# A change to a kernel

A Trainium2 kernel in Tile for eight cores. Each change is traced through the code before it is run; then its result is given, and at the end why.

## The inputs

From the reference program:

~~~python
kernel_name = 'mk_adj_resnorm_d4_adj_256_d4dc5c'
~~~

The reference program's inputs, by name, type and shape, before any split over the cores:

~~~text
x: bfloat16 [4096, 256]
adj: bfloat16 [4096, 4096]
L0_gnn_Wqkv: bfloat16 [256, 768]
L0_gnn_bqkv: bfloat16 [768]
L0_gnn_Wout: bfloat16 [256, 256]
L0_gnn_bout: bfloat16 [256]
L0_gnn_graph_bias: bfloat16 [1, 1, 1]
L1_gnn_W: bfloat16 [256, 256]
L1_gnn_a: bfloat16 [512]
L2_gnn_W: bfloat16 [256, 256]
L2_gnn_b: bfloat16 [256]
L3_gnn_W: bfloat16 [256, 256]
~~~

## The kernel

This version passes the check below.

~~~python
from concourse import bass, mybir, masks
BF = mybir.dt.bfloat16
F32 = mybir.dt.float32
I32 = mybir.dt.int32
ALU = mybir.AluOpType
ACTF = mybir.ActivationFunctionType
AX = mybir.AxisListType
EPS = 1e-5
D_LO, D_HI = 1e-25, 1e30
AB_HI = 30.0
T = 4
R = 8
KV = 516
GROUP = [list(range(R))]
def input_shard_spec():
    return {"adj": (("core_a", "core_b", "hbm"), None)}
def kernel(tc, ins, outs):
    nc = tc.nc
    pid = nc.sync.partition_id()
    pidv = nc.vector.partition_id()
    out = outs[0]
    with tc.sbuf_pool(name="keep", bufs=1) as keep, tc.sbuf_pool(name="work", bufs=2) as work:
        ET = mybir.EngineType
        early = tc.manual_schedule(engines={ET.PE, ET.Activation, ET.DVE, ET.Pool, ET.SP})
        early.__enter__()
        nc.scalar.preload_act_table_set("natural_log_exp_and_others")
        xo = keep.tile([128, T, 256], BF, name="xo")
        nc.sync.dma_start(out=xo[:], in_=ins["x"][bass.ds(pid * 512, 512), :].rearrange("(t p) d -> p t d", p=128))
        wqkv = keep.tile([128, 2, 768], BF, name="wqkv")
        bqk = keep.tile([128, 4], BF, name="bqk")
        bvr = keep.tile([1, 256], BF, name="bvr")
        gb = keep.tile([128, 1], BF, name="gb")
        ident = keep.tile([128, 128], BF, name="ident")
        qblk = keep.tile([128, 2, T, 2, 128], BF, name="qblk")
        a12 = keep.tile([128, 2, 2], BF, name="a12")
        a12s = keep.tile([128, 4], BF, name="a12s")
        bias0 = keep.tile([128, 256], BF, name="bias0")
        bias2 = keep.tile([128, 256], BF, name="bias2")
        wout = keep.tile([128, 2, 256], BF, name="wout")
        w1 = keep.tile([128, 2, 260], BF, name="w1")
        w2n = keep.tile([128, 2, 256], BF, name="w2n")
        w3 = keep.tile([128, 2, 256], BF, name="w3")
        eps = keep.tile([128, 1], F32, name="eps")
        nc.vector.memset(eps[:], EPS)
        onesc = keep.tile([128, 1], BF, name="onesc")
        nc.vector.memset(onesc[:], 1.0)
        onesr = keep.tile([1, 128], BF, name="onesr")
        nc.vector.memset(onesr[:], 1.0)
        bqkf = keep.tile([128, 4], F32, name="bqkf")
        gbf = keep.tile([128, 1], F32, name="gbf")
        adjT = [keep.tile([128, R, 512], BF, name=f"adjT{t}") for t in range(T)]
        kvs_all = keep.tile([128, T, KV], BF, name="kvs")
        kvs = [kvs_all[:, t, :] for t in range(T)]
        kva = [keep.tile([128, R, KV], BF, name=f"kva{t}") for t in range(T)]
        s1 = [keep.tile([128, 259], BF, name=f"s1_{t}") for t in range(T)]
        e1 = [keep.tile([128, R, 260], BF, name=f"e1_{t}") for t in range(T)]
        s2 = [keep.tile([128, 258], BF, name=f"s2_{t}") for t in range(T)]
        s3 = [keep.tile([128, 256], BF, name=f"s3_{t}") for t in range(T)]
        s4 = [keep.tile([128, 256], BF, name=f"s4_{t}") for t in range(T)]
        cb = keep.tile([128, 512], F32, name="cb")
        eb = keep.tile([128, 512], BF, name="eb")
        xb = keep.tile([128, T, 256], F32, name="xb")
        xn = keep.tile([128, T, 256], BF, name="xn")
        x2p = keep.tile([128, T, 256], F32, name="x2p")
        deg = keep.tile([128, T], F32, name="deg")
        dinv = keep.tile([128, T], F32, name="dinv")
        dinv2 = keep.tile([128, T], F32, name="dinv2")
        av = keep.tile([128, T], F32, name="av")
        w2T = keep.tile([128, 2, 256], BF, name="w2T")
        wa1r = keep.tile([128, 2, 2, 128], BF, name="wa1r")
        bad = keep.tile([128, T], F32, name="bad")
        flag = keep.tile([1, 1], I32, name="flag")
        shared = [a[:] for g in (kva, e1) for a in g]
        adjq = ins["adj"].rearrange("(q p) c -> q p c", p=128)
        outv = out[:, :].rearrange("(r t p) f -> t p r f", r=R, p=128)
        def gather(dst, src, cc, k):
            dst = dst[:, :, 0:src.shape[-1]]
            inc = cc.remote_dma_broadcast_einops(dst, src[:], remote_sem=cc.sems[k], repeat="R p f -> S p R f")
            cc.wait_inc(cc.sems[k], inc, acquire=[dst])
        def rsqrt(o, i, bias):
            nc.scalar.activation(o, i, ACTF.Ln, bias=bias)
            nc.scalar.activation(o, o, ACTF.Exp, scale=-0.5)
        def ln_tiles():
            return work.tile([128, 6], F32, name="st"), work.tile([128, 2], F32, name="mv"), work.tile([128, 1], F32, name="rs")
        def layernorm(src_ap, dst):
            st, mv, rs = ln_tiles()
            nc.vector.bn_stats(out=st[:], in_=src_ap)
            nc.vector.bn_aggr(out=mv[:], in_=st[:])
            rsqrt(rs[:], mv[:, 1:2], eps[:])
            nc.vector.tensor_scalar(out=dst, in0=src_ap, scalar1=mv[:, 0:1], scalar2=rs[:], op0=ALU.subtract, op1=ALU.mult)
        def transposed_stages(psum, src_bf):
            tp = psum.tile([128, 2, 128], BF, name="xtp", tag="ep", bufs=1)
            for k in range(2):
                nc.tensor.transpose(tp[:, k, :], src_bf[:, k * 128:(k + 1) * 128], ident[:])
            yield
            xt = work.tile([128, 2, 128], BF, name="xt")
            nc.scalar.copy(xt[:], tp[:])
            return xt
        def transposed(psum, src_bf, tag="ep"):
            tp = psum.tile([128, 2, 128], BF, name="xtp", tag=tag, bufs=2 if tag == "tp" else 1)
            for k in range(2):
                nc.tensor.transpose(tp[:, k, :], src_bf[:, k * 128:(k + 1) * 128], ident[:])
            xt = work.tile([128, 2, 128], BF, name="xt")
            nc.scalar.copy(xt[:], tp[:])
            return xt
        def accumulators(psa):
            return [psa.tile([128, 512], F32, name="accs", tag=f"accs{q}", bufs=1) for q in range(T)]
        def l0_head(acc, t, slow):
            a4 = acc[:, 0:260].rearrange("p (h c) -> p h c", h=4)
            den = work.tile([128, 4], F32, name="den")
            rc = work.tile([128, 4], F32, name="rc")
            nc.vector.reciprocal(rc[:], a4[:, :, 64])
            nc.vector.tensor_copy(den[:], a4[:, :, 64])
            if not slow:
                nc.vector.tensor_copy(deg[:, t:t + 1], acc[:, 260:261])
            o = work.tile([128, 4, 64], BF, name="o")
            nc.vector.tensor_tensor(out=o[:], in0=a4[:, :, 0:64], in1=rc[:].unsqueeze(2).to_broadcast([128, 4, 64]), op=ALU.mult)
            return den, o
        def l0_epilogue(ps, den, o, t, slow, cc):
            ot = yield from transposed_stages(ps, o[:].rearrange("p h c -> p (h c)"))
            yield
            py = ps.tile([128, 256], F32, name="py", tag="ep", bufs=1)
            for k in range(2):
                nc.tensor.matmul(py[:], lhsT=ot[:, k, :], rhs=wout[:, k, :], start=(k == 0), stop=(k == 1))
            yield
            y = work.tile([128, 256], F32, name="y")
            nc.vector.tensor_tensor(out=y[:], in0=py[:], in1=xb[:, t, :], op=ALU.add)
            yield
            st, mv, rs = ln_tiles()
            nc.vector.bn_stats(out=st[:], in_=y[:])
            nc.vector.bn_aggr(out=mv[:], in_=st[:])
            yield
            yield
            nc.scalar.activation(rs[:], mv[:, 1:2], ACTF.Ln, bias=eps[:])
            yield
            nc.scalar.activation(rs[:], rs[:], ACTF.Exp, scale=-0.5)
            yield
            nc.vector.tensor_scalar(out=xn[:, t, :], in0=y[:], scalar1=mv[:, 0:1], scalar2=rs[:], op0=ALU.subtract, op1=ALU.mult)
            yield
            yield
            x1T = yield from transposed_stages(ps, xn[:, t, :])
            yield
            pw = ps.tile([128, 386], F32, name="pw", tag="ep", bufs=1)
            for k in range(2):
                nc.tensor.matmul(pw[:, 0:258], lhsT=x1T[:, k, :], rhs=w1[:, k, 0:258], start=(k == 0), stop=False, skip_group_check=True)
            for k in range(2):
                nc.tensor.matmul(pw[:, 256:258], lhsT=x1T[:, k, :], rhs=w1[:, k, 258:260], start=False, stop=(k == 1), skip_group_check=True)
            if not slow:
                for k in range(2):
                    for x in range(2):
                        nc.tensor.matmul(pw[:, 258:386], lhsT=wa1r[:, k, x, :], rhs=x1T[:, k, :], start=False, stop=(k == 1 and x == 1), skip_group_check=True)
            yield
            c = slice(t * 128, (t + 1) * 128)
            if slow:
                nc.vector.tensor_copy(av[:, t:t + 1], pw[:, 256:257])
                nc.vector.tensor_copy(s1[t][:, 256:257], onesc[:])
                nc.vector.tensor_copy(s1[t][:, 257:258], pw[:, 257:258])
                nc.vector.tensor_copy(s1[t][:, 0:256], pw[:, 0:256])
            else:
                B = work.tile([128, 1], F32, name="B")
                nc.scalar.activation(B[:], pw[:, 257:258], ACTF.Exp)
                nc.scalar.activation(s1[t][:, 256:257], pw[:, 257:258], ACTF.Exp)
                nc.scalar.activation(eb[:, c], pw[:, 258:386], ACTF.Exp, scale=-0.8)
                nc.vector.tensor_copy(s1[t][:, 257:258], pw[:, 257:258])
                nc.vector.tensor_scalar(out=s1[t][:, 0:256], in0=pw[:, 0:256], scalar1=B[:], scalar2=None, op0=ALU.mult)
            nc.vector.tensor_tensor(out=s1[t][:, 258:259], in0=pw[:, 257:258], in1=s1[t][:, 257:258], op=ALU.subtract)
            gather(e1[t], s1[t], cc, 4 + t)
            if not slow:
                ok = work.tile([128, 6], F32, name="ok")
                nc.vector.tensor_scalar(out=cb[:, c], in0=pw[:, 258:386], scalar1=-0.8, scalar2=None, op0=ALU.mult)
                nc.vector.tensor_copy(ok[:, 4:6], pw[:, 256:258])
                yield
                nc.gpsimd.tensor_tensor(out=ok[:, 4:6], in0=ok[:, 4:6], in1=ok[:, 4:6], op=ALU.mult)
                nc.gpsimd.tensor_scalar(out=ok[:, 4:6], in0=ok[:, 4:6], scalar1=AB_HI * AB_HI, scalar2=None, op0=ALU.is_lt)
                hi = work.tile([128, 4], F32, name="hi")
                nc.gpsimd.tensor_scalar(out=hi[:], in0=den[:], scalar1=D_HI, scalar2=None, op0=ALU.is_lt)
                nc.gpsimd.tensor_scalar(out=ok[:, 0:4], in0=den[:], scalar1=D_LO, scalar2=None, op0=ALU.is_gt)
                nc.gpsimd.tensor_tensor(out=ok[:, 0:4], in0=ok[:, 0:4], in1=hi[:], op=ALU.mult)
                nc.gpsimd.tensor_tensor(out=ok[:, 0:2], in0=ok[:, 0:2], in1=ok[:, 2:4], op=ALU.mult)
                nc.gpsimd.tensor_tensor(out=ok[:, 0:2], in0=ok[:, 0:2], in1=ok[:, 4:6], op=ALU.mult)
                nc.gpsimd.tensor_tensor(out=ok[:, 0:1], in0=ok[:, 0:1], in1=ok[:, 1:2], op=ALU.mult)
                nc.gpsimd.tensor_scalar(out=bad[:, t:t + 1], in0=ok[:, 0:1], scalar1=-1.0, scalar2=1.0, op0=ALU.mult, op1=ALU.add)
            yield
        def l1_epilogue(ps, acc, t, cc):
            rc = work.tile([128, 1], F32, name="rc1")
            nc.vector.reciprocal(rc[:], acc[:, 256:257])
            y = work.tile([128, 256], F32, name="y")
            nc.vector.scalar_tensor_tensor(out=y[:], in0=acc[:, 0:256], scalar=rc[:], in1=xn[:, t, :], op0=ALU.mult, op1=ALU.add)
            st, mv, rs = ln_tiles()
            nc.vector.bn_stats(out=st[:], in_=y[:])
            nc.vector.bn_aggr(out=mv[:], in_=st[:])
            yield
            rsqrt(rs[:], mv[:, 1:2], eps[:])
            yield
            nc.vector.tensor_scalar(out=xn[:, t, :], in0=y[:], scalar1=mv[:, 0:1], scalar2=rs[:], op0=ALU.subtract, op1=ALU.mult)
            yield
            x2T = transposed(ps, xn[:, t, :], "tp")
            yield
            pz = ps.tile([128, 256], F32, name="pz", tag=("acc", "ep")[t % 2], bufs=1)
            for k in range(2):
                nc.tensor.matmul(pz[:], lhsT=x2T[:, k, :], rhs=w2T[:, k, :], start=(k == 0), stop=(k == 1))
            yield
            nc.vector.tensor_scalar(out=s2[t][:, 0:256], in0=pz[:], scalar1=dinv2[:, t:t + 1], scalar2=None, op0=ALU.mult)
            nc.gpsimd.tensor_copy(s2[t][:, 256:258], bad[:, t:t + 1].to_broadcast([128, 2]))
            gather(kva[t], s2[t], cc, 8 + t)
            nc.gpsimd.tensor_tensor(out=x2p[:, t, :], in0=xn[:, t, :], in1=bias2[:], op=ALU.add)
            yield
        def l2_epilogue(ps, acc, t, cc):
            y = work.tile([128, 256], F32, name="y")
            nc.vector.scalar_tensor_tensor(out=y[:], in0=acc[:, 0:256], scalar=dinv2[:, t:t + 1], in1=x2p[:, t, :], op0=ALU.mult, op1=ALU.add)
            st, mv, rs = ln_tiles()
            nc.vector.bn_stats(out=st[:], in_=y[:])
            nc.vector.bn_aggr(out=mv[:], in_=st[:])
            rsqrt(rs[:], mv[:, 1:2], eps[:])
            nc.vector.tensor_scalar(out=xn[:, t, :], in0=y[:], scalar1=mv[:, 0:1], scalar2=rs[:], op0=ALU.subtract, op1=ALU.mult)
            yield
            yield
            yield
            yield
            x3T = transposed(ps, xn[:, t, :], "tp")
            yield
            yield
            pz = ps.tile([128, 256], F32, name="pz", tag=("acc", "ep")[t % 2], bufs=1)
            for k in range(2):
                nc.tensor.matmul(pz[:], lhsT=x3T[:, k, :], rhs=w3[:, k, :], start=(k == 0), stop=(k == 1))
            nc.vector.tensor_scalar(out=s3[t][:], in0=pz[:], scalar1=dinv[:, t:t + 1], scalar2=None, op0=ALU.mult)
            gather(e1[t], s3[t], cc, 12 + t)
            yield
        def l3_epilogue(ps, acc, t, cc):
            hr = work.tile([128, 256], F32, name="hr")
            nc.scalar.activation(hr[:], acc[:, 0:256], ACTF.Relu, scale=dinv[:, t:t + 1])
            y = work.tile([128, 256], F32, name="y")
            nc.vector.tensor_tensor(out=y[:], in0=hr[:], in1=xn[:, t, :], op=ALU.add)
            layernorm(y[:], s4[t][:])
            gather(kva[t], s4[t], cc, 16 + t)
            nc.sync.dma_start(out=outv[t], in_=kva[t][:, :, 0:256])
            yield
        def propagate(ps, psa, src, epilogue, cc, active, advance, middle=None):
            acc = accumulators(psa)
            def part(t, q, last=False):
                for r in range(R):
                    nc.tensor.matmul(acc[q][:, 0:256], lhsT=adjT[t][:, r, q * 128:(q + 1) * 128], rhs=src[t][:, r, 0:256], start=(t == 0 and r == 0), stop=(t == T - 1 and r == R - 1))
                    if r % 4 == 3:
                        advance()
            for t, q in ((0, 0), (0, 1), (1, 0), (1, 1), (0, 2), (0, 3)):
                part(t, q)
            if middle:
                middle()
            for q in range(T):
                if q >= 2:
                    part(1, q)
                for t in range(2, T):
                    part(t, q)
                active.append(epilogue(ps, acc[q], q, cc))
        def sum_flags(ps):
            pfl = ps.tile([1, R], F32, name="pfl", tag="ep", bufs=1)
            for t in range(T):
                nc.tensor.matmul(pfl[:], lhsT=onesc[:], rhs=kva[t][:, :, 256], start=(t == 0), stop=(t == T - 1))
            fl = work.tile([1, 1], F32, name="fl")
            nc.vector.tensor_reduce(out=fl[:], in_=pfl[:], op=ALU.add, axis=AX.X)
            nc.vector.tensor_copy(flag[:], fl[:])
        def tail_layers(ps, psa, cc, active, advance, middle=None):
            propagate(ps, psa, kva, l2_epilogue, cc, active, advance)
            propagate(ps, psa, e1, l3_epilogue, cc, active, advance, middle)
            while active:
                advance()
        def slow_path():
            with (tc.psum_pool(name="ps", bufs=2) as ps, tc.psum_pool(name="psa", bufs=1) as psa,
                  tc.sbuf_pool(name="slow", bufs=1) as sl,
                  tc.collective(replica_groups=GROUP, shared_outs=shared, sems=20) as cc):
                na = sl.tile([128, R, T, 128], BF, name="na")
                mk = sl.tile([128, R, T, 128], BF, name="mk")
                s = sl.tile([128, T, R, 128], F32, name="s")
                p = sl.tile([128, T, R, 128], BF, name="p")
                ones = sl.tile([128, 128], BF, name="ones")
                nc.vector.memset(ones[:], 1.0)
                def chunks():
                    for t in range(T):
                        for g in (0, 4):
                            yield t, g, s[:, t, g:g + 4, :], na[:, g:g + 4, t, :], mk[:, g:g + 4, t, :]
                def masked(sc, mc, big):
                    pen = sl.tile([128, 4, 128], F32, name="pen", bufs=2)
                    nc.vector.tensor_scalar(out=pen[:], in0=mc, scalar1=big, scalar2=-big, op0=ALU.mult, op1=ALU.add)
                    nc.vector.tensor_tensor(out=sc, in0=sc, in1=mc, op=ALU.mult)
                    nc.vector.tensor_tensor(out=sc, in0=sc, in1=pen[:], op=ALU.add)
                def softmax_sum(acc_ap, rhs):
                    m = sl.tile([128, 1], F32, name="m")
                    flat = s[:].rearrange("p t r c -> p (t r c)")
                    nc.vector.tensor_reduce(out=m[:], in_=flat, op=ALU.max, axis=AX.X)
                    nm = sl.tile([128, 1], F32, name="nm")
                    nc.vector.tensor_scalar(out=nm[:], in0=m[:], scalar1=-1.0, scalar2=None, op0=ALU.mult)
                    for t in range(T):
                        nc.scalar.activation(p[:, t], s[:, t], ACTF.Exp, bias=nm[:])
                    for t in range(T):
                        tp = ps.tile([128, R, 128], BF, name="ptp", tag="tp")
                        for r in range(R):
                            nc.tensor.transpose(tp[:, r, :], p[:, t, r, :], ident[:])
                        pT = sl.tile([128, R, 128], BF, name="pT", bufs=2)
                        nc.vector.tensor_copy(pT[:], tp[:])
                        for r in range(R):
                            nc.tensor.matmul(acc_ap, lhsT=pT[:, r, :], rhs=rhs(t, r), start=(t == 0 and r == 0), stop=(t == T - 1 and r == R - 1), skip_group_check=True)
                def drain(gen):
                    for _ in gen:
                        pass
                for t in range(T):
                    gather(kva[t], kvs[t], cc, t)
                for q in range(T):
                    nc.sync.dma_start(out=na[:].rearrange("p r t c -> p (r t c)"), in_=adjq[q])
                    nc.vector.tensor_scalar(out=mk[:], in0=na[:], scalar1=0.0, scalar2=None, op0=ALU.not_equal)
                    o4 = sl.tile([128, 260], F32, name="o4")
                    for hd in range(4):
                        pr, hh = hd // 2, hd % 2
                        for t, g, sc, nac, mc in chunks():
                            S = psa.tile([128, 4, 128], F32, name="Sq", tag="accs0")
                            for r in range(4):
                                nc.tensor.matmul(S[:, r, :], lhsT=qblk[:, pr, q, hh, :], rhs=kva[t][:, g + r, pr * 128:(pr + 1) * 128], start=True, stop=True, skip_group_check=True)
                            gba = sl.tile([128, 4, 128], F32, name="gba", bufs=2)
                            nc.vector.tensor_scalar(out=gba[:], in0=nac, scalar1=gbf[:], scalar2=None, op0=ALU.mult)
                            nc.vector.scalar_tensor_tensor(out=sc, in0=S[:], scalar=0.125, in1=gba[:], op0=ALU.mult, op1=ALU.add)
                            masked(sc, mc, 1e9)
                        acc = psa.tile([128, 512], F32, name="acch", tag="accs1")
                        softmax_sum(acc[:, 0:65], lambda t, r: kva[t][:, r, 256 + hd * 65:256 + (hd + 1) * 65])
                        nc.vector.tensor_copy(o4[:, hd * 65:(hd + 1) * 65], acc[:, 0:65])
                    den, o = l0_head(o4, q, True)
                    drain(l0_epilogue(ps, den, o, q, True, cc))
                bf = sl.tile([128, T, R, 2], F32, name="bf")
                for t in range(T):
                    nc.vector.tensor_copy(bf[:, t], e1[t][:, :, 257:259])
                for q in range(T):
                    nc.sync.dma_start(out=na[:].rearrange("p r t c -> p (r t c)"), in_=adjq[q])
                    nc.vector.tensor_scalar(out=mk[:], in0=na[:], scalar1=0.0, scalar2=None, op0=ALU.is_gt)
                    own = mk[:, bass.ds(pidv, 1), q, :]
                    nc.vector.tensor_tensor(out=own, in0=own, in1=ident[:].unsqueeze(1), op=ALU.max)
                    for t, g, sc, nac, mc in chunks():
                        S = psa.tile([128, 4, 128], F32, name="bq", tag="accs0")
                        for r in range(4):
                            for x in range(2):
                                dg = sl.tile([128, 128], BF, name="dg", bufs=2)
                                nc.vector.tensor_scalar(out=dg[:], in0=ident[:], scalar1=bf[:, t, g + r, x:x + 1], scalar2=None, op0=ALU.mult)
                                nc.tensor.matmul(S[:, r, :], lhsT=ones[:], rhs=dg[:], start=(x == 0), stop=(x == 1), skip_group_check=True)
                        z = sl.tile([128, 4, 128], F32, name="z", bufs=2)
                        nc.vector.tensor_scalar(out=z[:], in0=S[:], scalar1=av[:, q:q + 1], scalar2=None, op0=ALU.add)
                        nc.vector.scalar_tensor_tensor(out=sc, in0=z[:], scalar=0.2, in1=z[:], op0=ALU.mult, op1=ALU.max)
                        masked(sc, mc, 9e15)
                    acc = psa.tile([128, 512], F32, name="acch", tag="accs1")
                    softmax_sum(acc[:, 0:257], lambda t, r: e1[t][:, r, 0:257])
                    h1 = sl.tile([128, 257], F32, name="h1", tag=f"h1_{q}")
                    nc.vector.tensor_copy(h1[:], acc[:, 0:257])
                    drain(l1_epilogue(ps, h1, q, cc))
                active = []
                def advance():
                    for a in list(active):
                        drain(a)
                        active.remove(a)
                tail_layers(ps, psa, cc, active, advance)
        with tc.psum_pool(name="ps", bufs=2) as ps, tc.collective(replica_groups=GROUP, shared_outs=shared, sems=20) as cc:
            psa_open = tc.psum_pool(name="psa", bufs=1, reuse_waits="tile")
            with tc.sbuf_pool(name="m0p", bufs=1) as m0p:
                m0 = [m0p.tile([128, R, 512], BF, name=f"m0_{t}") for t in range(T)]
                fac = {}
                bbs = {}
                def factors_sum(t):
                    bbs[t] = work.tile([128, R], F32, name="bb", tag=f"bb{t}", bufs=1)
                    nc.vector.tensor_tensor(out=bbs[t][:], in0=e1[t][:, :, 257], in1=e1[t][:, :, 258], op=ALU.add)
                def factors(t):
                    if t not in bbs:
                        factors_sum(t)
                    bb = bbs[t]
                    Ff = work.tile([128, R], F32, name="Ff", tag=f"Ff{t}", bufs=1)
                    nc.scalar.activation(Ff[:], bb[:], ACTF.Exp, scale=-0.8)
                    lf = work.tile([128, R], F32, name="lf", tag=f"lf{t}", bufs=1)
                    nc.vector.tensor_scalar(out=lf[:], in0=bb[:], scalar1=-0.8, scalar2=None, op0=ALU.mult)
                    fac[t] = (Ff, lf)
                with tc.sbuf_pool(name="l0", bufs=1) as l0, tc.psum_pool(name="pss", bufs=2) as pss:
                    anat = [l0.tile([128, R, T, 128], BF, name="anat", tag="anat", bufs=2) for q in range(T)]
                    def load_adj(eng, q):
                        eng.dma_start(out=anat[q][:].rearrange("p r t c -> p (r t c)"), in_=adjq[q])
                    nc.scalar.dma_start(out=wqkv[:], in_=ins["L0_gnn_Wqkv"].rearrange("(k p) n -> p k n", p=128))
                    with nc.allow_non_contiguous_dma(reason="small vectors"):
                        nc.scalar.dma_start(out=bqk[:], in_=ins["L0_gnn_bqkv"][0:512].rearrange("(c p) -> p c", p=128))
                        nc.scalar.dma_start(out=bvr[:], in_=ins["L0_gnn_bqkv"][512:768].rearrange("(o n) -> o n", o=1))
                        nc.scalar.dma_start(out=gb[:], in_=ins["L0_gnn_graph_bias"].rearrange("a b c -> a (b c)").to_broadcast([128, 1]))
                    load_adj(nc.sync, 0)
                    nc.sync.dma_start(out=w1[:, :, 0:256], in_=ins["L1_gnn_W"].rearrange("(k p) n -> p k n", p=128))
                    nc.sync.dma_start(out=w2n[:], in_=ins["L2_gnn_W"].rearrange("(k p) n -> p k n", p=128))
                    with nc.allow_non_contiguous_dma(reason="small vector"):
                        nc.sync.dma_start(out=a12s[:], in_=ins["L1_gnn_a"].rearrange("(c p) -> p c", p=128))
                    masks.make_identity(nc, ident[:])
                    nc.vector.memset(qblk[:], 0.0)
                    nc.vector.memset(kvs_all[:, :, 256:516].rearrange("p t (h c) -> p t h c", h=4)[:, :, :, 64:65], 1.0)
                    wps = ps.tile([128, 512], F32, name="wps", tag="ep", bufs=1)
                    for _ in range(7):
                        nc.tensor.matmul(wps[:], lhsT=qblk[:, 0, 0, 0, :], rhs=qblk[:, 0, 0:2, :, :], start=True, stop=True)
                    xoT = l0.tile([128, 2, 512], BF, name="xoT")
                    for k in range(2):
                        tp = ps.tile([128, 512], BF, name="tp0", tag="tp")
                        for t in range(T):
                            nc.tensor.transpose(tp[:, t * 128:(t + 1) * 128], xo[:, t, k * 128:(k + 1) * 128], ident[:])
                        (nc.vector.tensor_copy if k == 0 else nc.scalar.copy)(xoT[:, k, :], tp[:])
                    nc.vector.tensor_copy(bqkf[:], bqk[:])
                    nc.vector.tensor_copy(gbf[:], gb[:])
                    steps = [(q, t) for q in range(T) for t in range(T)]
                    items = [(q, t, r) for (q, t) in steps for r in range(0, R, 2)]
                    tps, ees, nzs, mms, Ss, pes, pms, accs = {}, {}, {}, {}, {}, {}, {}, {}
                    PE_BIAS = (6,)
                    gbi = l0.tile([128, 2, 128], BF, name="gbi")
                    for i in range(2):
                        nc.vector.tensor_scalar(out=gbi[:, i, :], in0=ident[:], scalar1=gbf[:], scalar2=8.0, op0=ALU.mult, op1=ALU.mult)
                    def b_transpose(n):
                        if n < len(steps):
                            q, t = steps[n]
                            tps[n] = ps.tile([128, R, 128], BF, name="tpa", tag="tp")
                            for r in range(R):
                                nc.tensor.transpose(tps[n][:, r, :], anat[q][:, r, t, :], ident[:])
                    def b_copy(n):
                        if n < len(steps):
                            q, t = steps[n]
                            nc.vector.tensor_copy(adjT[t][:, :, q * 128:(q + 1) * 128], tps[n][:])
                    def b_exp(n):
                        if n < len(steps):
                            ees[n] = l0.tile([128, 6, 128], BF, name="ee", bufs=2)
                            nc.scalar.activation(ees[n][:, 0:6, :], tps[n][:, 0:6, :], ACTF.Exp, scale=gbf[:])
                    def b_nonzero(n):
                        if n < len(steps):
                            q, t = steps[n]
                            nzs[n] = l0.tile([128, R, 128], BF, name="nz", bufs=2)
                            nc.vector.tensor_scalar(out=nzs[n][:], in0=adjT[t][:, :, q * 128:(q + 1) * 128], scalar1=0.0, scalar2=None, op0=ALU.not_equal)
                    def b_mask(n):
                        if n < len(steps):
                            mms[n] = l0.tile([128, 6, 128], BF, name="mm", bufs=2)
                            nc.vector.tensor_tensor(out=mms[n][:, 0:6, :], in0=ees.pop(n)[:, 0:6, :], in1=nzs[n][:, 0:6, :], op=ALU.mult)
                    def b_mask1(n):
                        q, t = steps[n]
                        qc = slice(q * 128, (q + 1) * 128)
                        nc.gpsimd.tensor_scalar(out=m0[t][:, :, qc], in0=adjT[t][:, :, qc], scalar1=0.0, scalar2=None, op0=ALU.is_gt)
                    def own_mask1(n):
                        q, t = steps[n]
                        if t == q:
                            own = m0[t][:, bass.ds(pidv, 1), q * 128:(q + 1) * 128]
                            nc.vector.tensor_tensor(out=own, in0=own, in1=ident[:].unsqueeze(1), op=ALU.max)
                    def scores(n):
                        if n < len(items):
                            q, t, r = items[n]
                            Ss[n] = pss.tile([128, 4, 2, 128], F32, name="S", tag="S", bufs=2)
                            if r in PE_BIAS:
                                for i in range(2):
                                    for hh in range(2):
                                        nc.tensor.matmul(Ss[n][:, 2 * hh:2 * hh + 2, i, :], lhsT=anat[q][:, r + i, t, :], rhs=gbi[:], start=(i == 0), stop=False, skip_group_check=True)
                            for i in range(2):
                                for pr in range(2):
                                    for hh in range(2):
                                        pp = slice(hh * 64, hh * 64 + 64)
                                        nc.tensor.matmul(Ss[n][:, 2 * hh + pr, i, :], lhsT=kva[t][pp, r + i, pr * 128:(pr + 1) * 128], rhs=qblk[pp, pr, q, hh, :], start=(r not in PE_BIAS), stop=True, skip_group_check=True)
                    def expo(n):
                        pes[n] = l0.tile([128, 4, 2, 128], BF, name="pe", bufs=3)
                        nc.scalar.activation(pes[n][:], Ss.pop(n)[:], ACTF.Exp, scale=0.125)
                    def mask(n):
                        q, t, r = items[n]
                        pms[n] = l0.tile([128, 4, 2, 128], BF, name="pm", bufs=4)
                        nc.vector.tensor_tensor(out=pms[n][:], in0=pes.pop(n)[:], in1=(nzs if r in PE_BIAS else mms)[n // 4][:, r:r + 2, :].unsqueeze(1).to_broadcast([128, 4, 2, 128]), op=ALU.mult)
                    def values(n):
                        q, t, r = items[n]
                        if t == 0 and r == 0:
                            accs[q] = ps.tile([128, 261], F32, name="acc", tag="acc", bufs=1)
                        acc, pm = accs[q], pms.pop(n)
                        for i in range(2):
                            first, last = (t == 0 and r + i == 0), (t == T - 1 and r + i == R - 1)
                            for hd in range(4):
                                nc.tensor.matmul(acc[:, hd * 65:(hd + 1) * 65], lhsT=pm[:, 2 * (hd % 2) + hd // 2, i, :], rhs=kva[t][:, r + i, 256 + hd * 65:256 + (hd + 1) * 65], start=(first and hd == 0), stop=last, skip_group_check=True)
                            nc.tensor.matmul(acc[:, 260:261], lhsT=adjT[t][:, r + i, q * 128:(q + 1) * 128], rhs=onesc[:], start=False, stop=last, skip_group_check=True)
                    pk0 = pss.tile([128, 2, 128], F32, name="pk0", tag="S", bufs=2)
                    pkr = pss.tile([128, 2, 512], F32, name="pkr", tag="S", bufs=2)
                    def keys(dst, c0, c1):
                        for pr in range(2):
                            for k in range(2):
                                nc.tensor.matmul(dst[:, pr, 0:c1 - c0], lhsT=wqkv[:, k, 256 + pr * 128:256 + (pr + 1) * 128], rhs=xoT[:, k, c0:c1], start=(k == 0), stop=(k == 1), skip_group_check=True)
                    def key_bias(src, t0, t1):
                        for pr in range(2):
                            nc.vector.tensor_scalar(out=kvs_all[:, t0:t1, pr * 128:(pr + 1) * 128], in0=src[:, pr, 0:(t1 - t0) * 128].rearrange("p (t c) -> p t c", t=t1 - t0), scalar1=bqkf[:, 2 + pr:3 + pr], scalar2=None, op0=ALU.add)
                    def own_v(t, tag):
                        pv = ps.tile([128, 256], F32, name="pv", tag=tag, bufs=1)
                        for k in range(2):
                            nc.tensor.matmul(pv[:], lhsT=xoT[:, k, t * 128:(t + 1) * 128], rhs=wqkv[:, k, 512:768], start=(k == 0), stop=False)
                        nc.tensor.matmul(pv[:], lhsT=onesr[:], rhs=bvr[:], start=False, stop=True)
                        v4 = kvs[t][:, 256:516].rearrange("p (h c) -> p h c", h=4)
                        nc.scalar.copy(v4[:, :, 0:64], pv[:].rearrange("p (h c) -> p h c", h=4))
                    def own_q(q0, q1):
                        n = (q1 - q0) * 128
                        for pr in range(2):
                            pq = ps.tile([128, q1 - q0, 128], F32, name="pq", tag="acc" if q0 + pr == 0 else "ep", bufs=1)
                            for k in range(2):
                                nc.tensor.matmul(pq[:], lhsT=wqkv[:, k, pr * 128:(pr + 1) * 128], rhs=xoT[:, k, q0 * 128:q1 * 128], start=(k == 0), stop=(k == 1))
                            yield
                            for hh in range(2):
                                pp = slice(hh * 64, hh * 64 + 64)
                                if pr == 0:
                                    nc.vector.tensor_scalar(out=qblk[pp, pr, q0:q1, hh, :], in0=pq[pp, :, :], scalar1=bqkf[pp, pr:pr + 1], scalar2=None, op0=ALU.add)
                                else:
                                    nc.scalar.activation(qblk[pp, pr, q0:q1, hh, :], pq[pp, :, :], ACTF.Identity, bias=bqkf[pp, pr:pr + 1])
                            yield
                            if pr == 0:
                                yield
                    keys(pk0, 0, 128)
                    key_bias(pk0, 0, 1)
                    own_v(0, "ep")
                    gather(kva[0], kvs[0], cc, 0)
                    for _ in own_q(0, 1):
                        pass
                    keys(pkr, 128, 512)
                    key_bias(pkr, 1, 4)
                    for t in range(1, T):
                        own_v(t, ("acc", "ep")[t % 2])
                        gather(kva[t], kvs[t], cc, t)
                    b_transpose(0)
                    b_exp(0)
                    b_copy(0)
                    b_nonzero(0)
                    b_mask(0)
                    scores(0)
                    b_transpose(1)
                    load_adj(nc.gpsimd, 1)
                    with nc.allow_non_contiguous_dma(reason="small vectors"):
                        nc.gpsimd.dma_start(out=bias0[:], in_=ins["L0_gnn_bout"].rearrange("(o n) -> o n", o=1).to_broadcast([128, 256]))
                        nc.gpsimd.dma_start(out=bias2[:], in_=ins["L2_gnn_b"].rearrange("(o n) -> o n", o=1).to_broadcast([128, 256]))
                    nc.gpsimd.dma_start(out=wout[:], in_=ins["L0_gnn_Wout"].rearrange("(k p) n -> p k n", p=128))
                    nc.gpsimd.dma_start(out=w3[:], in_=ins["L3_gnn_W"].rearrange("(k p) n -> p k n", p=128))
                    def later_weights():
                        yield from own_q(1, T)
                        for t in range(T):
                            nc.gpsimd.tensor_tensor(out=xb[:, t, :], in0=xo[:, t, :], in1=bias0[:], op=ALU.add)
                        nc.vector.tensor_copy(a12[:], a12s[:].rearrange("p (s k) -> p k s", s=2))
                        w1T = l0.tile([128, 2, 256], BF, name="w1T")
                        for (src, dst) in ((w1, w1T), (w2n, w2T)):
                            tp = ps.tile([128, 2, 256], BF, name="tpw", tag="ep", bufs=1)
                            for a in range(2):
                                for b in range(2):
                                    nc.tensor.transpose(tp[:, b, a * 128:(a + 1) * 128], src[:, a, b * 128:(b + 1) * 128], ident[:])
                            yield
                            nc.vector.tensor_copy(dst[:], tp[:])
                            yield
                            if src is w1:
                                yield
                        for k in range(2):
                            pa = ps.tile([128, 2], F32, name="pa", tag="ep", bufs=1)
                            for c in range(2):
                                nc.tensor.matmul(pa[:], lhsT=w1T[:, c, k * 128:(k + 1) * 128], rhs=a12[:, c, :], start=(c == 0), stop=(c == 1))
                            yield
                            nc.vector.tensor_copy(w1[:, k, 256:258], pa[:])
                            nc.vector.tensor_tensor(out=w1[:, k, 258:260], in0=pa[:], in1=w1[:, k, 256:258], op=ALU.subtract)
                            for x in range(2):
                                nc.vector.tensor_copy(wa1r[:, k, x, :], w1[:, k, 256 + 2 * x:257 + 2 * x].to_broadcast([128, 128]))
                            if k == 0:
                                yield
                    load_adj(nc.sync, 2)
                    load_adj(nc.sync, 3)
                    extra = None
                    def finish_values(m):
                        values(m)
                        q = items[m][0]
                        if m % 16 == 15:
                            return l0_epilogue(ps, *l0_head(accs[q], q, False), q, False, cc)
                    for n, (q, t, r) in enumerate(items):
                        st, i = n // 4, n % 4
                        scores(n + 1)
                        expo(n)
                        fresh = finish_values(n - 2) if n > 1 else None
                        if i == 0:
                            b_copy(st + 1)
                            if st > 3:
                                own_mask1(st - 4)
                        mask(n)
                        if i == 1:
                            b_transpose(st + 2)
                            b_nonzero(st + 1)
                        elif i == 2:
                            b_exp(st + 1)
                        elif i == 3:
                            b_mask(st + 1)
                            b_mask1(st)
                        if n == 55:
                            factors_sum(0)
                            factors_sum(1)
                        if n == 58:
                            factors(0)
                            factors(1)
                        if n == 2:
                            fresh = later_weights()
                        if fresh:
                            for _ in extra or ():
                                pass
                            extra = fresh
                        elif extra:
                            next(extra, None)
                    for _ in extra:
                        pass
                    finish_values(len(items) - 2)
                    last = finish_values(len(items) - 1)
                def degree_scales():
                    rsqrt(dinv[:], deg[:], 0.0)
                    yield
                    zz = work.tile([128, T], F32, name="zz")
                    nc.vector.tensor_scalar(out=zz[:], in0=deg[:], scalar1=0.0, scalar2=None, op0=ALU.is_equal)
                    dd = work.tile([128, T], F32, name="dd")
                    nc.vector.tensor_tensor(out=dd[:], in0=deg[:], in1=zz[:], op=ALU.add)
                    yield
                    rsqrt(dd[:], dd[:], 0.0)
                    yield
                    yield
                    nc.vector.tensor_scalar(out=zz[:], in0=zz[:], scalar1=-1.0, scalar2=1.0, op0=ALU.mult, op1=ALU.add)
                    nc.vector.tensor_tensor(out=dinv2[:], in0=dd[:], in1=zz[:], op=ALU.mult)
                with tc.sbuf_pool(name="l1", bufs=1, reuse_waits="tile") as l1:
                    psa = psa_open.__enter__()
                    acc = accumulators(psa)
                    def on_act(r, k):
                        return r % 3 == 1 and (k >= late or k % 2)
                    def prepare(k):
                        t, r, q0, q1 = tasks[k]
                        if t not in fac:
                            factors(t)
                        c, n = slice(q0 * 128, q1 * 128), (q1 - q0) * 128
                        pf = l1.tile([128, 2, n], BF, name="pf", tag="pf", bufs=5)
                        for i in range(2):
                            if on_act(r + i, k):
                                rl = l1.tile([128, n], F32, name="rl", tag="rl", bufs=2)
                                nc.scalar.activation(rl[:], cb[:, c], ACTF.Relu, bias=fac[t][1][:, r + i:r + i + 1])
                                nc.scalar.activation(pf[:, i, :], rl[:], ACTF.Exp)
                            elif r + i == 6:
                                nc.gpsimd.tensor_scalar(out=pf[:, i, :], in0=eb[:, c], scalar1=fac[t][0][:, r + i:r + i + 1], scalar2=1.0, op0=ALU.mult, op1=ALU.max)
                        return pf
                    def products(t, r2, q0, q1, pm):
                        for r in (r2, r2 + 1):
                            for q in range(q0, q1):
                                nc.tensor.matmul(acc[q][:, 0:257], lhsT=pm[:, r - r2, (q - q0) * 128:(q - q0 + 1) * 128], rhs=e1[t][:, r, 0:257], start=(t == 0 and r == 0), stop=(t == T - 1 and r == R - 1))
                    active = [last]
                    def staged(gen, delay):
                        for _ in range(delay):
                            yield
                        yield from gen
                    def advance():
                        for g in list(active):
                            try:
                                next(g)
                            except StopIteration:
                                active.remove(g)
                    pairs = range(0, R, 2)
                    tasks = [(0, r, 0, 3) for r in pairs] + [(1, r, 0, 3) for r in (0, 2)]
                    late = len(tasks)
                    tasks += [(0, r, 3, 4) for r in pairs] + [(1, r, 3, 4) for r in (0, 2)] + [(1, r, 0, 4) for r in (4, 6)]
                    tasks += [(t, r, 0, 2) for t in (2, 3) for r in pairs]
                    half = len(tasks)
                    tasks += [(t, r, 2, 4) for t in (2, 3) for r in pairs]
                    pfs, masked = {}, []
                    def apply_mask(t, r, q0, q1, pf):
                        c = slice(q0 * 128, q1 * 128)
                        pm = l1.tile([128, 2, (q1 - q0) * 128], BF, name="pm1", tag="pm1", bufs=4)
                        nc.vector.tensor_tensor(out=pm[:], in0=pf[:], in1=m0[t][:, r:r + 2, c], op=ALU.mult)
                        return t, r, q0, q1, pm
                    for _ in range(2):
                        advance()
                    for k, task in enumerate(tasks):
                        if k == late:
                            while active:
                                advance()
                            active.append(degree_scales())
                            own_mask1(len(steps) - 1)
                        for a in range(k, min(k + 3, len(tasks) if k >= late else late)):
                            if a not in pfs:
                                pfs[a] = prepare(a)
                        t, r, q0, q1 = task
                        c, n, pf = slice(q0 * 128, q1 * 128), (q1 - q0) * 128, pfs.pop(k)
                        pfs[k] = None
                        for i in range(2):
                            if not on_act(r + i, k) and r + i != 6:
                                nc.vector.tensor_scalar(out=pf[:, i, :], in0=eb[:, c], scalar1=fac[t][0][:, r + i:r + i + 1], scalar2=1.0, op0=ALU.mult, op1=ALU.max)
                                advance()
                        if k:
                            masked.append(apply_mask(*unmasked))
                            advance()
                        if len(masked) > 1:
                            products(*masked.pop(0))
                        unmasked = (t, r, q0, q1, pf)
                        if k == half + 1:
                            active += [staged(l1_epilogue(ps, acc[0], 0, cc), 2), staged(l1_epilogue(ps, acc[1], 1, cc), 4)]
                    masked.append(apply_mask(*unmasked))
                    while masked:
                        products(*masked.pop(0))
                    active += [l1_epilogue(ps, acc[2], 2, cc), l1_epilogue(ps, acc[3], 3, cc)]
            tail_layers(ps, psa, cc, active, advance, lambda: sum_flags(ps))
            psa_open.__exit__(None, None, None)
            early.__exit__(None, None, None)
        need = nc.values_load(flag[0:1, 0:1], min_val=0, max_val=4096)
        with tc.If(need > 0):
            slow_path()
~~~

## The check

Each version is built for the chip and then run in the instruction-level simulator with its race detector on. The run must end, and the outputs must be finite and agree with the reference within bounds. A version can fail by a data race, a semaphore race, a deadlock, NaN or inf, wrong values, a read of memory that it has not written, or a refusal by the build. The simulator fills memory that was never written with NaN and refuses most reads of bytes that still belong to an earlier tile. Tile gives a tile its slot at its first write; tiles of one tag take their slots in the order in which the code first writes them, while other ready work may be reordered; a deadlock over slots is found when the kernel is built.

## Change 1, to the kernel above

~~~diff
--- before.py
+++ after.py
@@ -124,6 +124,10 @@
                 nc.tensor.matmul(py[:], lhsT=ot[:, k, :], rhs=wout[:, k, :], start=(k == 0), stop=(k == 1))
             yield
             y = work.tile([128, 256], F32, name="y")
+            if t == T - 1:
+                yield
+                yield
+                yield
             nc.vector.tensor_tensor(out=y[:], in0=py[:], in1=xb[:, t, :], op=ALU.add)
             yield
             st, mv, rs = ln_tiles()
@@ -181,7 +185,8 @@
                 nc.gpsimd.tensor_tensor(out=ok[:, 0:1], in0=ok[:, 0:1], in1=ok[:, 1:2], op=ALU.mult)
                 nc.gpsimd.tensor_scalar(out=bad[:, t:t + 1], in0=ok[:, 0:1], scalar1=-1.0, scalar2=1.0, op0=ALU.mult, op1=ALU.add)
             yield
-        def l1_epilogue(ps, acc, t, cc):
+        def l1_epilogue(ps, acc, t, cc, spread=False):
+            rest = range(2 if spread else 1)
             rc = work.tile([128, 1], F32, name="rc1")
             nc.vector.reciprocal(rc[:], acc[:, 256:257])
             y = work.tile([128, 256], F32, name="y")
@@ -189,17 +194,31 @@
             st, mv, rs = ln_tiles()
             nc.vector.bn_stats(out=st[:], in_=y[:])
             nc.vector.bn_aggr(out=mv[:], in_=st[:])
-            yield
-            rsqrt(rs[:], mv[:, 1:2], eps[:])
-            yield
+            for _ in rest:
+                yield
+            nc.scalar.activation(rs[:], mv[:, 1:2], ACTF.Ln, bias=eps[:])
+            if spread:
+                yield
+            nc.scalar.activation(rs[:], rs[:], ACTF.Exp, scale=-0.5)
+            for _ in rest:
+                yield
             nc.vector.tensor_scalar(out=xn[:, t, :], in0=y[:], scalar1=mv[:, 0:1], scalar2=rs[:], op0=ALU.subtract, op1=ALU.mult)
-            yield
-            x2T = transposed(ps, xn[:, t, :], "tp")
-            yield
+            for _ in rest:
+                yield
+            tp = ps.tile([128, 2, 128], BF, name="xtp", tag="tp", bufs=2)
+            for k in range(2):
+                nc.tensor.transpose(tp[:, k, :], xn[:, t, k * 128:(k + 1) * 128], ident[:])
+            if spread:
+                yield
+            x2T = work.tile([128, 2, 128], BF, name="xt")
+            nc.scalar.copy(x2T[:], tp[:])
+            for _ in rest:
+                yield
             pz = ps.tile([128, 256], F32, name="pz", tag=("acc", "ep")[t % 2], bufs=1)
             for k in range(2):
                 nc.tensor.matmul(pz[:], lhsT=x2T[:, k, :], rhs=w2T[:, k, :], start=(k == 0), stop=(k == 1))
-            yield
+            for _ in rest:
+                yield
             nc.vector.tensor_scalar(out=s2[t][:, 0:256], in0=pz[:], scalar1=dinv2[:, t:t + 1], scalar2=None, op0=ALU.mult)
             nc.gpsimd.tensor_copy(s2[t][:, 256:258], bad[:, t:t + 1].to_broadcast([128, 2]))
             gather(kva[t], s2[t], cc, 8 + t)
@@ -643,10 +662,10 @@
                             except StopIteration:
                                 active.remove(g)
                     pairs = range(0, R, 2)
-                    tasks = [(0, r, 0, 3) for r in pairs] + [(1, r, 0, 3) for r in (0, 2)]
+                    tasks = [(0, r, 0, 3) for r in pairs] + [(1, r, 0, 3) for r in (0, 2)] + [(2, r, 0, 2) for r in (0, 2)]
                     late = len(tasks)
                     tasks += [(0, r, 3, 4) for r in pairs] + [(1, r, 3, 4) for r in (0, 2)] + [(1, r, 0, 4) for r in (4, 6)]
-                    tasks += [(t, r, 0, 2) for t in (2, 3) for r in pairs]
+                    tasks += [(2, r, 0, 2) for r in (4, 6)] + [(3, r, 0, 2) for r in pairs]
                     half = len(tasks)
                     tasks += [(t, r, 2, 4) for t in (2, 3) for r in pairs]
                     pfs, masked = {}, []
@@ -680,10 +699,14 @@
                             products(*masked.pop(0))
                         unmasked = (t, r, q0, q1, pf)
                         if k == half + 1:
-                            active += [staged(l1_epilogue(ps, acc[0], 0, cc), 2), staged(l1_epilogue(ps, acc[1], 1, cc), 4)]
+                            active += [staged(l1_epilogue(ps, acc[0], 0, cc, True), 1), staged(l1_epilogue(ps, acc[1], 1, cc, True), 4)]
                     masked.append(apply_mask(*unmasked))
                     while masked:
                         products(*masked.pop(0))
+                        advance()
+                        advance()
+                    while active:
+                        advance()
                     active += [l1_epilogue(ps, acc[2], 2, cc), l1_epilogue(ps, acc[3], 3, cc)]
             tail_layers(ps, psa, cc, active, advance, lambda: sum_flags(ps))
             psa_open.__exit__(None, None, None)
~~~

### Trace

1. The hunks in order.
 - `l0_epilogue`: three bare yields for `t == T - 1` between the `y` tile() call and its first write. `py` (tag `ep`, bufs=1) is held longer.
 - `l1_epilogue`: new parameter `spread`. `rsqrt` is unrolled to its Ln and Exp; `transposed` is inlined with tag `tp`, name `xt`; more yields. Touches `y`, `mv`, `rs`, `xt`, `tp`, and `pz` on `acc` or `ep`.
 - `tasks`: `(2, 0, 0, 2)` and `(2, 2, 0, 2)` move before `late`. Touches `pf`, `e1[2]`, `m0[2]`, `fac[2]`, `acc[0]`, `acc[1]`.
 - Loop end: staged delay 2 becomes 1, `spread=True`, two advances per trailing product, and a full drain before epilogues 2 and 3.

2. Task counts. Before: late = 4+2 = 6, then 4+2+2 = 8 to reach 14, then 8 for half = 22, total 30. After: late = 4+2+2 = 8, then 8 to reach 16, then 2+4 for half = 22, total 30. Each (t, r, q) still occurs once: for t=2 and q in 0..1, r 0 and 2 come early, r 4 and 6 late.

3. Is `acc[0]` finished when its epilogue is queued? At iteration k the mask of task k-1 is appended and `len(masked) > 1` pops task k-2. At k = half+1 = 23 that is task 21, `(3, 6, 0, 2)`, whose r=7 carries stop for `acc[0]` and `acc[1]`. Start is still t=0, r=0 in task 0 for q 0..2 and in task 8 for q=3, the first write in each bank. Each accumulator has its own 2 KiB tile, so regrouping t=2 between t=1 pieces clears nothing. The sum is only reordered.

4. Does moving t=2 forward read `e1[2]` before it is gathered? Task 6 is prepared at k=4, since `range(4, min(7, 8))` includes 6. `factors(2)` then runs `factors_sum(2)`, reading `e1[2][:, :, 257]` and 258. The t=2 epilogue is created when `m % 16 == 15` with m=47, so n=49; it advances from n=50 to 63 and `for _ in extra: pass` drains it before l1 opens. Its `gather(e1[t], s1[t], cc, 4 + t)` and `wait_inc(... acquire=[dst])` are therefore already issued. The VectorE queue may now stall at k=4 for peers' s1[2], while `last` still owes s1[3]. Every core issues gather 6 before that read, and gather 6 needs nothing from gather 7, so no cycle forms between cores.

5. Other operands of tasks 6 and 7. `eb` columns 0:256 come from epilogues 0 and 1, complete. `m0[2]` columns 0:256 come from `b_mask1(2)` and `b_mask1(6)` in the main loop. The diagonal update applies only for t == q, so q in 0..1 with t=2 needs none. `own_mask1(15)` at late concerns `m0[3]`, q=3, first used in the final tasks. These reads have writers.

6. Does `on_act` leave part of a `pf` unwritten? Task 6 has r 0,1 at k=6, even and below late, so VectorE writes both. Task 7 has r 2,3; neither gives remainder 1, so VectorE writes both. Other tasks use the same k in `prepare` and in the loop, and `late` is 8 in both. Each half has exactly one writer.

7. `pf` slots: at k the live tiles are at most k-1 (unmasked) and k..k+2, which is 4 of 5. At k=7, `min(10, 8)` prepares nothing new; at k=8, 8..10 are prepared. `rl` sees at most one use per pair, bufs=2, and is consumed at once. `pm1` has at most 2 or 3 live of 4.

8. The longer l0 tail for t=3. `py` holds `ep` for three more advances. `later_weights` and `own_q`, which also use `ep`, had ended by the end of the item loop, and prepare and products take nothing from `ps`. `y` receives its slot at the add. At k == late, `while active: advance()` would issue anything left of `last`; `gather(e1[3])`, `cb` and `eb` for q=3 are issued by then. Only then do `prepare(8)` and the loop body of task 8 read `cb[:, 384:512]` and `eb[:, 384:512]`. More yields cannot push a writer past its reader.

9. `degree_scales` is appended at late and has five pieces; at least one advance runs per k, so by k=23 `dinv2` has been emitted. `s2` reads it later.

10. The spread l1 generator, by next(): 0 rc, y, stats; 2 Ln; 3 Exp; 5 xn; 7 transposes; 8 copy; 10 pz; 12 s2, gather, x2p. `rest` is a range, so it can be iterated repeatedly. Delay 1 against 4 sets the pair three advances apart. Could two overlapping generators exhaust a tag? `y`, `mv`, `rs`, `xt`, `rc1` and `tp` have two slots for two generators. `pz` takes `acc` for t=0 and `ep` for t=1, whose earlier holders (`accs[3]`, `pw`) are already read. With epilogues 2 and 3 appended only after the drain, no third user appears.

11. Operand legality in the inlined code: `tp` is BF for a BF transpose, `xn[:, t, k * 128:(k + 1) * 128]` is the same slice the helper took, and the ScalarE copy reads PSUM into SBUF. Ln writes `rs` before Exp reads it; Tile orders that pair. With `spread=False`, `rest` gives one yield each and reproduces the old stages, for epilogues 2 and 3 and the slow path.

12. PSUM banks: while epilogue 0 reads `acc[0]`, PE writes `acc[2]` and `acc[3]` for tasks 22 on, separate tags. The Trainium skill's page on PSUM makes a collision a matter of bank and quadrant, so these accesses do not meet.

13. The end. After k=29 `masked` holds 28 and gains 29: two products, four advances, then the drain. Gathers 8 and 9 are issued before `propagate` reads `kva[0]` and `kva[1]`. Epilogues 2 and 3 read `acc[2]`, `acc[3]` on the first advance, inside part (0,0); the new accumulator for q=2 is first written in the fifth part. They finish in six pieces, while part (2,0) comes after six parts, 12 advances, so gathers 10 and 11 precede their readers.

14. Could a peer overwrite `kva[0]` too soon? Its s2[0] needs `acc[0]` with t=3, hence this core's s1[3], which follows all layer-0 reads of `kva`. The t=3 tasks for q 0..1 still precede half, so that chain survives.

15. Weighing: no step left a fault open. The riskiest new access is the early `factors_sum(2)` read of `e1[2]`, closed by `for _ in extra: pass` together with `acquire=[dst]`. Next comes slot use by the staggered epilogues, closed by two slots per tag and the drain. The forecast is that the version passes.

Verdict before the run: it passes the check (chance of passing: 90 in 100).

### Result

The version passed the check.

## Why change 1 passed

A near version deadlocked:

~~~text
concourse.bass_interp.DeadlockException: Deadlock detected!
Tile y_2801 (needed by I-2802, InstTensorScalarPtr from kernel.py::195) is waiting for a slot of tag 'y' (without tag= or offset=, a tile's tag is its name) of pool 'work' (bufs=2); all of that tag's slots are held by y_2738, y_2792.
If the tiles on a line above must be live at the same time, raise bufs= for their tag or give some of them another tag.
Core 0, ins I-2806, InstBNStats from kernel.py::199 deadlocked waiting for instruction I-2802, InstTensorScalarPtr from kernel.py::195 to complete in instruction I-2806
[cut]
~~~

From that version to this one:

~~~diff
--- before.py
+++ after.py
@@ -190,14 +190,8 @@
             rc = work.tile([128, 1], F32, name="rc1")
             nc.vector.reciprocal(rc[:], acc[:, 256:257])
-            if spread:
-                yield
             y = work.tile([128, 256], F32, name="y")
             nc.vector.scalar_tensor_tensor(out=y[:], in0=acc[:, 0:256], scalar=rc[:], in1=xn[:, t, :], op0=ALU.mult, op1=ALU.add)
-            if spread:
-                yield
             st, mv, rs = ln_tiles()
             nc.vector.bn_stats(out=st[:], in_=y[:])
-            if spread:
-                yield
             nc.vector.bn_aggr(out=mv[:], in_=st[:])
             for _ in rest:
@@ -706,8 +700,12 @@
                         unmasked = (t, r, q0, q1, pf)
                         if k == half + 1:
-                            active += [staged(l1_epilogue(ps, acc[0], 0, cc, True), 2), staged(l1_epilogue(ps, acc[1], 1, cc, True), 4)]
+                            active += [staged(l1_epilogue(ps, acc[0], 0, cc, True), 1), staged(l1_epilogue(ps, acc[1], 1, cc, True), 4)]
                     masked.append(apply_mask(*unmasked))
                     while masked:
                         products(*masked.pop(0))
+                        advance()
+                        advance()
+                    while active:
+                        advance()
                     active += [l1_epilogue(ps, acc[2], 2, cc), l1_epilogue(ps, acc[3], 3, cc)]
             tail_layers(ps, psa, cc, active, advance, lambda: sum_flags(ps))
~~~

The place most likely to break was tag `y` of pool `work`, with two slots, when epilogues 2 and 3 join epilogues 0 and 1. From `k` = 24 to 29 there are 2+1+2+3+2+1 = 11 advances.

In the near version epilogue 1 started after four delays and reached its `xn` write, the last read of its `y`, at its ninth `next()`, so at advance 13. Nothing advanced in the trailing products, so at advance 12 epilogues 2 and 3 each wrote a new `y` first. The third, likely `y_2801`, needed a slot while `y_2738` (likely epilogue 1) and `y_2792` (likely epilogue 2) held both. The releasing read stood behind I-2802 in VectorE's written order, which `tc.manual_schedule` fixes here, hence the cycle.

Here the three removed yields bring the `xn` write to the sixth `next()`: advance 10 for epilogue 1, and 7 for epilogue 0 with delay 1. Four trailing advances follow, and `while active:` drains the rest before epilogues 2 and 3 are appended. Either the drain or the removed yields alone should free the slots (not run). The deciding rule comes from the stated checker rules and the message: a tile's slot comes at first write, in code order, and two slots cannot hold three live tiles.

On a chip. No chip run of this version is shown, and a pass in the simulator leaves that open.

The trace in hindsight. The forecast was right. Step 10 decided it: two slots per tag for two generators, and the drain keeping a third user out.

Its call numbers count from 0 and are right. "2 Ln; 3 Exp; 5 xn; 7 transposes; 8 copy; 10 pz; 12 s2" are calls 3, 4, 6, 8, 9, 11 and 13 when the first call counts as 1, as in the section above. The three-advance spacing still holds.

Step 13's trailing count stands: two products and four advances. So do step 4's advances from n=50 to 63. The pass settles the doubts about the early `e1[2]` read and about the tag slots in the simulator. Step 15 ranked the slot question second, though the near version failed there.

To carry over. When staggered epilogues gain yields, count the advances up to each tile's last read and compare them with the point where the next epilogues first write the same tag. Draining the earlier generators before appending the later ones bounds the live tiles.
